# A change to a kernel

A Trainium2 kernel in Tile for eight cores. Each change is traced through the code before it is run; then its result is given, and at the end why.

## The inputs

From the reference program:

~~~python
kernel_name = 'mk_seq_postln_d1_jaxref_r4_920df3'
_drawn_inputs = setup_float32
def setup_float32(seed: int=0):
    np.random.seed(seed)
    _w = jnp.asarray
    def _L0_attn_setup():
        import jax, jax.numpy as jnp
        import numpy as np
        B, T, C, H = (2, 512, 256, 16)
        HS = C // H
        def _rope_cos_sin(t, hs):
            pos = jnp.arange(t, dtype=jnp.float32)[:, None]
            i = jnp.arange(1, hs // 2 + 1, dtype=jnp.float32)[None]
            theta = 1.0 / 10000.0 ** (2.0 * (i - 1.0) / hs)
            ang = pos * theta
            return (jnp.cos(ang), jnp.sin(ang))
        def _apply_rope(u, cos, sin):
            u2 = u.reshape(*u.shape[:-1], HS // 2, 2)
            x0, x1 = (u2[..., 0], u2[..., 1])
            c = cos[None, None]
            s = sin[None, None]
            r0 = x0 * c - x1 * s
            r1 = x0 * s + x1 * c
            return jnp.stack([r0, r1], axis=-1).reshape(u.shape)
        key = jax.random.key(0)
        ks = jax.random.split(key, 5)
        return {'x': jax.random.normal(ks[0], (B, T, C), dtype=jnp.float32), 'W_qkv': jax.random.normal(ks[1], (C, 3 * C), dtype=jnp.float32) * 0.02, 'b_qkv': jax.random.normal(ks[2], (3 * C,), dtype=jnp.float32) * 0.02, 'W_proj': jax.random.normal(ks[3], (C, C), dtype=jnp.float32) * 0.02, 'b_proj': jax.random.normal(ks[4], (C,), dtype=jnp.float32) * 0.02}
    _L0_attn_in = _L0_attn_setup()
    def _L0_ffn_setup():
        import jax, jax.numpy as jnp
        import numpy as np
        B, S, D = (4, 512, 256)
        E = 8
        DFF = 1024
        CAP_FACTOR = 1.25
        key = jax.random.key(0)
        ks = jax.random.split(key, 4)
        std_gate = float(np.sqrt(0.1 / D))
        inputs = jax.random.normal(ks[0], (B, S, D), dtype=jnp.float32)
        gate_w = jax.random.normal(ks[1], (E, D), dtype=jnp.float32) * std_gate
        w1 = jax.random.normal(ks[2], (E, D, DFF), dtype=jnp.float32) * (1.0 / np.sqrt(D))
        b1 = jnp.zeros((E, DFF), dtype=jnp.float32)
        w2 = jax.random.normal(ks[3], (E, DFF, D), dtype=jnp.float32) * (1.0 / np.sqrt(DFF))
        b2 = jnp.zeros((E, D), dtype=jnp.float32)
        return {'inputs': inputs, 'gate_w': gate_w, 'w1': w1, 'b1': b1, 'w2': w2, 'b2': b2}
    _L0_ffn_in = _L0_ffn_setup()
    _d = {'L0_attn_x': _L0_attn_in['x'], 'L0_attn_W_qkv': _L0_attn_in['W_qkv'], 'L0_attn_b_qkv': _L0_attn_in['b_qkv'], 'L0_attn_W_proj': _L0_attn_in['W_proj'], 'L0_attn_b_proj': _L0_attn_in['b_proj'], 'L0_ffn_gate_w': _L0_ffn_in['gate_w'], 'L0_ffn_w1': _L0_ffn_in['w1'], 'L0_ffn_b1': _L0_ffn_in['b1'], 'L0_ffn_w2': _L0_ffn_in['w2'], 'L0_ffn_b2': _L0_ffn_in['b2']}
    _x0 = _d['L0_attn_x']
    _d['L0_attn_x'] = jax.random.normal(jax.random.fold_in(jax.random.key(0), 1), (2, 2048, 256), dtype=_x0.dtype)
    del _x0
    return _d
def setup_float32(seed=0):
    import zlib
    import numpy as np
    out = dict(_drawn_inputs(seed))
    spreads = {'L0_ffn_b1': (0.0, 0.569), 'L0_ffn_b2': (0.0, 0.406)}
    factors = {'L0_attn_W_qkv': 6.14, 'L0_attn_b_qkv': 4.281, 'L0_attn_W_proj': 3.342}
    for name, (base, spread) in spreads.items():
        noise = np.random.default_rng([zlib.crc32(name.encode()), seed]).standard_normal(out[name].shape)
        drawn = base * np.exp(spread * noise) if base else spread * noise
        out[name] = jnp.asarray(drawn.astype(out[name].dtype))
    for name, factor in factors.items():
        out[name] = (out[name] * factor).astype(out[name].dtype)
    return out
def setup_inputs():
    return {k: jnp.asarray(v).astype(jnp.bfloat16) for k, v in setup_float32(0).items()}
~~~

## The kernel

This version passes the check below. Lines that stand in the diff are not repeated here, as marked.

~~~python
import contextlib
import numpy as np
import ml_dtypes
import concourse.bass as bass
import concourse.tile as tile
from concourse import mybir
F32 = mybir.dt.float32
BF = mybir.dt.bfloat16
H16 = mybir.dt.float16
U32 = mybir.dt.uint32
ALU = mybir.AluOpType
ACTF = mybir.ActivationFunctionType
# ... lines 13 to 18 stand in the diff
        "L0_attn_x": ("core_a", None, None),
        "L0_attn_W_qkv": (None, ("core_b", "hbm")),
        "L0_attn_b_qkv": (("core_b", "hbm"),),
    }
def _consts():
    p = np.arange(128)
    same = (p[:, None] // 32) == (p[None, :] // 32)
    fold = same & ((p[:, None] % 16) == (p[None, :] % 16))
    tri = p[None, :] >= p[:, None]
    bf = np.concatenate([np.eye(128), tri, np.ones((128, 128))], 1).astype(ml_dtypes.bfloat16)
    iota = np.broadcast_to(np.arange(512)[None, :], (128, 512))
    h16 = np.concatenate([fold, np.eye(128), np.ones((128, 128)), iota], 1).astype(np.float16)
    selc = p[:, None] == (32 * np.arange(4)[None, :] + 16)
    iop = p[:, None] + 128 * np.arange(4)[None, :]
    eoff = np.broadcast_to(SL * np.arange(8)[None, :] - 1, (128, 8))
    io8 = np.broadcast_to(np.arange(8)[None, :], (128, 8))
    f32 = np.concatenate([np.eye(128), selc, iop, eoff, io8], 1).astype(np.float32)
    t = np.arange(T, dtype=np.float32)
    i = np.arange(8, dtype=np.float32)
    theta = (1.0 / np.float32(10000.0) ** (2.0 * i / 16)).astype(np.float32)
    ang = t[None, :] * theta[:, None]
# ... lines 40 to 46 stand in the diff
    V, S, G, PE = nc.vector, nc.scalar, nc.gpsimd, nc.tensor
    x = ins["L0_attn_x"]
    out = outs[0]
    cb, ch, cf, ctab, clt = _consts()
    d_bf = nc.inline_tensor(cb, name="cst_bf")
    d_h = nc.inline_tensor(ch, name="cst_h")
    d_f = nc.inline_tensor(cf, name="cst_f")
    d_t = nc.inline_tensor(ctab, name="cst_t")
    d_lt = nc.inline_tensor(clt, name="cst_lt")
    with contextlib.ExitStack() as st:
        cp = st.enter_context(tc.sbuf_pool(name="cp", bufs=1))
        wp = st.enter_context(tc.sbuf_pool(name="wp", bufs=2))
        pp = st.enter_context(tc.sbuf_pool(name="pp", bufs=3))
        pq = st.enter_context(tc.sbuf_pool(name="pq", bufs=7))
        ps = st.enter_context(tc.psum_pool(name="ps", bufs=3))
        p1 = st.enter_context(tc.psum_pool(name="p1", bufs=1))
        def pS(shape, dt=F32, name="pS"):
            return ps.tile(shape, dt, name=name, tag="S")
        def pN(shape, dt=F32, name="pN"):
            return p1.tile(shape, dt, name=name, tag="N")
        kbf = cp.tile([128, 384], BF, name="kbf")
        kh = cp.tile([128, 384 + 512], H16, name="kh")
        kf = cp.tile([128, 128 + 4 + 4 + 8 + 8], F32, name="kf")
        tab = cp.tile([128, T], H16, name="tab")
        w = cp.tile([128, 3, 192], BF, name="w")
        V.memset(w[:, 2, :], 0.0)
        xb = cp.tile([128, 16, 256], BF, name="xb", tag="A")
        def load_x(c):
            nc.sync.dma_start(out=xb[:, 4 * c:4 * c + 4, :],
                              in_=x[0, 512 * c:512 * c + 512, :].rearrange("(t p) d -> p t d", p=128))
        def load_tab(c):
            nc.scalar.dma_start(out=tab[:, 512 * c:512 * c + 512], in_=d_t[:, 512 * c:512 * c + 512])
        load_x(0)
# ... lines 80 to 88 stand in the diff
        load_tab(1)
        load_tab(2)
        nc.sync.dma_start(out=kf[:], in_=d_f[:, :])
        identb, tri, onesb = kbf[:, 0:128], kbf[:, 128:256], kbf[:, 256:384]
        fold, identh, onesh, iota = kh[:, 0:128], kh[:, 128:256], kh[:, 256:384], kh[:, 384:]
        identf, selc, iop, eoff, io8 = kf[:, 0:128], kf[:, 128:132], kf[:, 132:136], kf[:, 136:144], kf[:, 144:152]
        wpj = cp.tile([128, 4, 272], BF, name="wpj")
        G.memset(wpj[:], 0.0)
        for h in range(4):
            nc.sync.dma_start(out=wpj[32 * h:32 * h + 16, :, 0:256],
                              in_=ins["L0_attn_W_proj"].rearrange("(g h d) c -> h d g c", h=4, d=16)[h])
        rows = cp.tile([1, 272], BF, name="rows")
        nc.sync.dma_start(out=rows[:, 0:256], in_=ins["L0_attn_b_proj"][:].unsqueeze(0))
        bpc = cp.tile([128, 2], BF, name="bpc")
        nc.sync.dma_start(out=bpc[:], in_=ins["L0_attn_b_proj"].rearrange("(k p) -> p k", p=128))
        b2r = cp.tile([8, 256], BF, name="b2r")
        nc.sync.dma_start(out=b2r[:], in_=ins["L0_ffn_b2"][:, :])
        gw = cp.tile([8, 256], BF, name="gw")
        nc.sync.dma_start(out=gw[:], in_=ins["L0_ffn_gate_w"][:, :])
        b1r = cp.tile([64, 128], BF, name="b1r")
        nc.sync.dma_start(out=b1r[:], in_=ins["L0_ffn_b1"].rearrange("e (k f) -> (e k) f", f=128))
        w1 = cp.tile([128, 8, 2, 1024], BF, name="w1")
        w2 = cp.tile([128, 8, 8, 256], BF, name="w2")
        for e in range(8):
# ... lines 113 to 120 stand in the diff
        eps = cp.tile([128, 1], F32, name="eps")
        G.memset(eps[:], 1e-5)
        S.activation(out=warm[:], in_=warm[:], func=ACTF.Exp)
        wv = w[:].rearrange("p k c -> p (k c)").rearrange("p (m c) -> p m c", c=48)
        wq = cp.tile([128, 3, 128], BF, name="wq")
        wk = cp.tile([128, 3, 128], BF, name="wk")
        for dst, o in ((wk, 16), (wq, 0)):
            dv = dst[:].rearrange("p k c -> p (k c)").rearrange("p (m c) -> p m c", c=32)
            V.tensor_copy(out=dv[:, :, 0:16], in_=wv[:, :, o:o + 16])
            d2 = dv[:, :, 16:32].rearrange("p m (i two) -> p m i two", two=2)
            s2 = wv[:, :, o:o + 16].rearrange("p m (i two) -> p m i two", two=2)
            V.tensor_scalar(out=d2[:, :, :, 0], in0=s2[:, :, :, 1], scalar1=-1.0, scalar2=None, op0=ALU.mult)
            V.tensor_copy(out=d2[:, :, :, 1], in_=s2[:, :, :, 0])
        wvv = cp.tile([128, 3, 64], BF, name="wvv")
        V.tensor_copy(out=wvv[:].rearrange("p k (h c) -> p (k h) c", c=16), in_=wv[:, :, 32:48])
        bps = pN([128, 512], name="bps")
        PE.matmul(bps[:, 0:1], lhsT=wq[0:1, 2, :], rhs=onesb[0:1, 0:1], start=True, stop=True)
        PE.matmul(bps[:, 1:2], lhsT=wk[0:1, 2, :], rhs=onesb[0:1, 0:1], start=True, stop=True)
        PE.matmul(bps[:, 64:128], lhsT=onesb[0:1, :], rhs=wvv[0:1, 2, :], start=True, stop=True)
        bcol = cp.tile([128, 128], F32, name="bcol")
        V.tensor_copy(out=bcol[:, 0:2], in_=bps[:, 0:2])
        V.tensor_copy(out=bcol[:, 64:128], in_=bps[:, 64:128])
        xT = cp.tile([128, 2, T], BF, name="xT", tag="B")
        tq = cp.tile([128, T], H16, name="tq")
        tk = cp.tile([128, T], H16, name="tk")
        kk = cp.tile([128, T], H16, name="kk")
        va = cp.tile([128, 16, 4, 32], H16, name="va")
        G.memset(va[:], 1.0)
        yn = cp.tile([128, T], H16, name="yn")
        def prep_x(c, tp=None):
            tp = pN([128, 2, 4, 128], BF, name="tp")[:] if tp is None else tp
# ... lines 152 to 163 stand in the diff
            cs = slice(512 * c, 512 * c + 512)
            kf_ = pN([128, 512], name="kf_")[:] if kf_ is None else kf_
            PE.matmul(kf_, lhsT=fold, rhs=tk[:, cs], start=True, stop=True)
            V.tensor_copy(out=kk[:, cs], in_=kf_)
# ... lines 168 to 174 stand in the diff
                            in0=vp[:].rearrange("p t (h d) -> p t h d", d=16),
                            in1=bcol[:, 64:128].rearrange("p (h d) -> p h d", d=16).unsqueeze(1).broadcast_to([128, 4, 4, 16]),
                            op=ALU.add)
        def first_prep():
            tps = pS([128, 2, 1024], BF, name="tps")
            qk = [pS([128, 2, 512], name="qk") for _ in range(2)]
# ... lines 181 to 189 stand in the diff
                self.c, self.O, self.n = c, None, 4 * c + 3
            def segs(self, k):
                d = 4 * self.c
                if k <= d:
                    return [(k, 0, 512, 0)], 512
                if k == d + 1:
                    return [(d + 1, 128, 384, 0), (d + 3, 384, 128, 384)], 512
                return [(d + 2, 256, 256, 0)], 256
            def score(self, k):
                c, d = self.c, 4 * self.c
                segs, wd = self.segs(k)
                sps = [pS([128, 2, 512], name="sp") for _ in range(2)]
                for h in range(4):
                    hs = slice(32 * h, 32 * h + 32)
                    for (j, qo, wid, col) in segs:
                        q0 = 512 * c + qo
                        PE.matmul(sps[h // 2][:, h % 2, col:col + wid], lhsT=kk[hs, 128 * j:128 * j + 128],
                                  rhs=tq[hs, q0:q0 + wid], start=True, stop=True)
                pts = []
                for sp in sps:
                    pt = pq.tile([128, 2, 512], BF, name="pt")
                    S.activation(out=pt[:, :, 0:wd], in_=sp[:, :, 0:wd], func=ACTF.Exp, scale=0.25)
                    for (j, qo, wid, col) in segs:
                        if j >= d:
                            m = pt[:, :, col:col + 128]
                            V.tensor_tensor(out=m, in0=m, in1=tri.unsqueeze(1).broadcast_to([128, 2, 128]), op=ALU.mult)
                    pts.append(pt)
                return pts
            def value(self, k, pts):
                if self.O is None:
                    self.O = p1.tile([128, 512], F32, name="O", tag="O")
                segs, _ = self.segs(k)
                for (j, qo, wid, col) in segs:
                    for h in range(4):
                        PE.matmul(self.O[32 * h:32 * h + 32, qo:qo + wid], lhsT=va[:, j, h, :],
                                  rhs=pts[h // 2][:, h % 2, col:col + wid], start=k == 0, stop=k == self.n - 1)
                if k == self.n - 1:
                    normalise(self.c, self.O)
        def attention(chunks, aux, after):
            steps = [(ch, k) for ch in chunks for k in range(ch.n)]
            pend = []
            for i in range(len(steps) + 2):
                if i < len(steps):
                    ch, k = steps[i]
                    pend.append((ch, k, ch.score(k)))
                if i >= 2:
                    ch, k, pts = pend.pop(0)
                    ch.value(k, pts)
                    if k == ch.n - 1:
                        for f in after.get(ch.c, ()):
                            f()
                for f in aux.get(i, ()):
                    f()
        def normalise(c, O):
            ot = wp.tile([128, 512], F32, name="ot")
            V.transpose(out=ot[:], in_=O[:])
            o3 = ot[:].rearrange("p (b r) -> p b r", r=32)
            rc = wp.tile([128, 16], F32, name="rc")
            V.reciprocal(out=rc[:], in_=o3[:, :, 16])
# ... lines 249 to 255 stand in the diff
        b1c = cp.tile([128, 8, 8], BF, name="b1c")
        G.memset(xid[:], 0.0)
        def setup_gate():
            tg = pN([128, 2, 8], BF, name="tg")
            for k in range(2):
                PE.transpose(tg[:, k, :], gw[:, 128 * k:128 * k + 128], identb[0:8, 0:8])
            V.tensor_copy(out=gT[:], in_=tg[:])
            for k in range(2):
                V.tensor_copy(out=xid[:, k, 128 * k:128 * k + 128], in_=identb)
                V.tensor_copy(out=xid[:, k, 256:264], in_=gT[:, k, :])
            tw = pN([128, 2, 4, 128], BF, name="tw")
            for k in range(2):
                for g in range(4):
                    PE.transpose(tw[:, k, g, :], wpj[:, g, 128 * k:128 * k + 128], identb)
            wT = wp.tile([128, 2, 4, 128], BF, name="wT")
            V.tensor_copy(out=wT[:], in_=tw[:])
            gp = pN([128, 64], name="gp")
            for g in range(4):
                for k in range(2):
                    PE.matmul(gp[:, 8 * g:8 * g + 8], lhsT=wT[:, k, g, :], rhs=gT[:, k, :], start=k == 0, stop=k == 1)
            for k in range(2):
                PE.matmul(gp[:, 32:40], lhsT=onesb, rhs=gT[:, k, :], start=k == 0, stop=k == 1)
            for k in range(2):
                PE.matmul(gp[0:1, 40:48], lhsT=bpc[:, k:k + 1], rhs=gT[:, k, :], start=k == 0, stop=k == 1)
            gp4 = gp[:, 0:32].rearrange("p (g e) -> p g e", g=4)
            V.tensor_copy(out=wpj[:, :, 256:264], in_=gp4)
            V.tensor_tensor(out=wpj[:, :, 264:272], in0=gp4, in1=wpj[:, :, 256:264], op=ALU.subtract)
            V.tensor_scalar(out=ngs[:], in0=gp[:, 32:40], scalar1=-1.0, scalar2=None, op0=ALU.mult)
            V.tensor_copy(out=rows[:, 256:264], in_=gp[0:1, 40:48])
            V.tensor_tensor(out=rows[:, 264:272], in0=gp[0:1, 40:48], in1=rows[:, 256:264], op=ALU.subtract)
        def setup_experts():
            tb = pN([128, 64], BF, name="tb")
            PE.transpose(tb[:], b1r[:], identb[0:64, 0:64])
            V.tensor_copy(out=b1c[:].rearrange("p a b -> p (a b)"), in_=tb[:])
        xr = cp.tile([128, 8, 2, 2, 128], BF, name="xr")
        def send_x():
            with tc.collective(replica_groups=ALL, shared_outs=[xr[:]], sems=1) as cc:
                tot = 0
                xv = xT[:].rearrange("p k (h s f) -> p k h s f", h=2, s=8)
                for k in range(2):
                    for o in range(2):
                        tot += cc.remote_dma_broadcast_einops(xr[:, :, k, o, :], xv[:, k, o], remote_sem=cc.sems[0],
                                                              rearrange="R p S f -> S p R f")
                cc.wait_inc(cc.sems[0], tot, acquire=[xr[:]])
        recv = [cp.tile([128, 8, 128], H16, name=f"recv{o}") for o in range(2)]
        def send_y(o):
            with tc.collective(replica_groups=ALL, shared_outs=[recv[o][:]], sems=1) as cc:
                inc = cc.remote_dma_broadcast_einops(
                    recv[o][:], yn[:, 1024 * o:1024 * o + 1024].rearrange("p (s f) -> p s f", s=8),
                    remote_sem=cc.sems[0], rearrange="R p S f -> S p R f")
                cc.wait_inc(cc.sems[0], inc, acquire=[recv[o][:]])
        x1 = cp.tile([128, 2, 2, 256], F32, name="x1")
        x1h = cp.tile([128, 2, 2, 256], H16, name="x1h")
        mask = cp.tile([128, 2, 2, 8], BF, name="mask")
        incl = cp.tile([128, 2, 2, 8], F32, name="incl")
        cnt = cp.tile([128, 2, 2, 8], F32, name="cnt")
        pr = cp.tile([128, 2, 2], F32, name="pr")
        slot = cp.tile([128, 2, 2], F32, name="slot")
        def small(shape, dt, name):
            return wp.tile(shape, dt, name=name)
        def rstd_of(mv, n):
            r = small([128, n], F32, "rstd")
# ... lines 318 to 351 stand in the diff
            for b in range(2):
                V.max_with_indices(out_max=mx[:, b, :], out_indices=ix[:, b, :], in_=lg[:, b, :])
# ... lines 354 to 375 stand in the diff
            for b in range(2):
# ... lines 377 to 413 stand in the diff
                    e = 2 * q + i
                    hp = ptile("hp").rearrange("p (f s) -> p f s", f=8)
                    for f in range(8):
                        for k in range(2):
                            PE.matmul(hp[:, f, :], lhsT=w1[:, e, k, 128 * f:128 * f + 128], rhs=xs[:, k, SL * e:SL * e + SL],
                                      start=k == 0, stop=k == 1)
                    hT = pp.tile([128, 8, SL], BF, name="hT")
# ... lines 421 to 445 stand in the diff
            call = cp.tile([128, 8, 32], F32, name="call")
            with tc.collective(replica_groups=ALL, shared_outs=[call[:]], sems=1) as cc:
# ... lines 448 to 464 stand in the diff
            V.scalar_tensor_tensor(out=rk[:], in0=rk[:], scalar=float(CAP) + 0.5, in1=pr[:], op0=ALU.is_lt, op1=ALU.mult)
        fo = cp.tile([128, 2, 2, 256], BF, name="fo")
        def finish(o, aps):
            mv = small([128, 2, 2], F32, "mvf")
            z = small([128, 2, 256], F32, "zf")
            for b in range(2):
                V.scalar_tensor_tensor(out=z[:, b, :], in0=aps[b], scalar=rk[:, b, o:o + 1], in1=x1[:, b, o, :],
                                       op0=ALU.mult, op1=ALU.add)
                s6 = small([128, 6], F32, "s6f")
                V.bn_stats(out=s6[:], in_=z[:, b, :])
                V.bn_aggr(out=mv[:, b, :], in_=s6[:])
            rstd = rstd_of(mv, 2)
            for b in range(2):
                V.tensor_scalar(out=fo[:, b, o, :], in0=z[:, b, :], scalar1=mv[:, b, 0:1], scalar2=rstd[:, b:b + 1],
                                op0=ALU.subtract, op1=ALU.mult)
            every = cp.tile([128, 2, 8, 256], BF, name="every", tag="AB"[o])
            with tc.collective(replica_groups=ALL, shared_outs=[every[:]], sems=1) as cc:
                inc = cc.remote_dma_broadcast_einops(every[:], fo[:, :, o, :], remote_sem=cc.sems[0],
# ... lines 483 to 490 stand in the diff
        def sbank(name):
            if not left:
                t3 = pS([128, 2, 512], name=name)
                left.extend(t3[:, i, :] for i in range(2))
# ... lines 495 to 522 stand in the diff
~~~

## The check

Each version is built for the chip and then run in the instruction-level simulator with its race detector on. The run must end, and the outputs must be finite and agree with the reference within bounds. A version can fail by a data race, a semaphore race, a deadlock, NaN or inf, wrong values, a read of memory that it has not written, or a refusal by the build. The simulator fills memory that was never written with NaN and refuses most reads of bytes that still belong to an earlier tile. Tile gives a tile its slot at its first write; tiles of one tag take their slots in the order in which the code first writes them, while other ready work may be reordered; a deadlock over slots is found when the kernel is built.

## Change 1, to the kernel above

~~~diff
--- before.py
+++ after.py
@@ -13,6 +13,7 @@
 AX = mybir.AxisListType
 ALL = [list(range(8))]
 T, C, NE, DFF, CAP = 2048, 256, 8, 1024, 640
+POS = {0: 0, 3: 1, 1: 2, 2: 3}
 SL = 64
 def input_shard_spec():
     return {
@@ -40,7 +41,8 @@
     cs = np.repeat(np.cos(ang), 2, axis=0)
     sn = np.repeat(np.sin(ang), 2, axis=0)
     tab = np.tile(np.concatenate([cs, sn], 0), (4, 1)).astype(np.float16)
-    lt = (np.arange(8)[None, :] < np.arange(8)[:, None]).astype(np.float32)
+    start = np.array([[128 * c + (1024 if c >= 4 else 0), 512 + 128 * c] for c in range(8)])
+    lt = (start[None, None] < start.T[:, :, None, None].transpose(1, 0, 2, 3)).astype(np.float32).reshape(8, 32)
     return bf, h16, f32, tab, lt
 def kernel(tc, ins, outs):
     nc = tc.nc
@@ -80,9 +82,9 @@
         nc.scalar.dma_start(out=kbf[:], in_=d_bf[:, :])
         nc.sync.dma_start(out=w[:, 0:2, :], in_=ins["L0_attn_W_qkv"].rearrange("(k p) c -> p k c", p=128))
         nc.sync.dma_start(out=w[0:1, 2, :], in_=ins["L0_attn_b_qkv"][:].unsqueeze(0))
-        load_x(3)
         load_tab(0)
         nc.scalar.dma_start(out=kh[:], in_=d_h[:, :])
+        load_x(3)
         load_tab(3)
         load_x(1)
         load_x(2)
@@ -113,8 +115,8 @@
             nc.sync.dma_start(out=w1[:, e], in_=ins["L0_ffn_w1"][e].rearrange("(k p) f -> p k f", p=128))
             nc.sync.dma_start(out=w2[:, e], in_=ins["L0_ffn_w2"][e].rearrange("(k p) d -> p k d", p=128))
         pid = nc.sync.partition_id()
-        ltt = cp.tile([128, 8], F32, name="ltt")
-        nc.sync.dma_start(out=ltt[:], in_=d_lt[bass.ds(pid, 1), :].broadcast_to([128, 8]))
+        ltt = cp.tile([128, 32], F32, name="ltt")
+        nc.sync.dma_start(out=ltt[:], in_=d_lt[bass.ds(pid, 1), :].broadcast_to([128, 32]))
         warm = cp.tile([128, 1], F32, name="warm")
         G.memset(warm[:], 0.0)
         S.preload_act_table_set("natural_log_exp_and_others")
@@ -152,12 +154,12 @@
             for k in range(2):
                 for t in range(4):
                     PE.transpose(tp[:, k, t, :], xb[:, 4 * c + t, 128 * k:128 * k + 128], identb)
-            V.tensor_copy(out=xT[:, :, 512 * c:512 * c + 512], in_=tp.rearrange("p k t q -> p k (t q)"))
+            V.tensor_copy(out=xT[:, :, 512 * POS[c]:512 * POS[c] + 512], in_=tp.rearrange("p k t q -> p k (t q)"))
         def prep_q(c, dst, ww, bi, q=None):
-            cs = slice(512 * c, 512 * c + 512)
+            cs, xs_ = slice(512 * c, 512 * c + 512), slice(512 * POS[c], 512 * POS[c] + 512)
             q = pN([128, 512], name="q")[:] if q is None else q
             for k in range(2):
-                PE.matmul(q, lhsT=ww[:, k, :], rhs=xT[:, k, cs], start=k == 0, stop=k == 1)
+                PE.matmul(q, lhsT=ww[:, k, :], rhs=xT[:, k, xs_], start=k == 0, stop=k == 1)
             V.scalar_tensor_tensor(out=dst[:, cs], in0=q, scalar=bcol[:, bi:bi + 1], in1=tab[:, cs],
                                    op0=ALU.add, op1=ALU.mult)
         def prep_f(c, kf_=None):
@@ -168,7 +170,7 @@
         def prep_v(c):
             vp = pN([128, 4, 64], name="vp")
             for t in range(4):
-                ts = slice(512 * c + 128 * t, 512 * c + 128 * t + 128)
+                ts = slice(512 * POS[c] + 128 * t, 512 * POS[c] + 128 * t + 128)
                 for k in range(2):
                     PE.matmul(vp[:, t, :], lhsT=xT[:, k, ts], rhs=wvv[:, k, :], start=k == 0, stop=k == 1)
             V.tensor_tensor(out=va[:, 4 * c:4 * c + 4, :, 0:16],
@@ -181,9 +183,8 @@
             t4 = tps[:].rearrange("p a (k t q) -> p a k t q", k=2, t=4)
             prep_x(0, t4[:, 0])
             prep_q(0, tk, wk, 1, qk[0][:, 0, :])
-            prep_x(3, t4[:, 1])
+            prep_q(0, tq, wq, 0, qk[1][:, 0, :])
             prep_f(0, qk[0][:, 1, :])
-            prep_q(3, tq, wq, 0, qk[1][:, 0, :])
             prep_v(0)
         class Chunk:
             def __init__(self, c):
@@ -249,7 +250,7 @@
             yt = wp.tile([128, 512], H16, name="yt")
             V.tensor_tensor(out=yt[:].rearrange("p (b r) -> p b r", r=32), in0=o3,
                             in1=rc[:].unsqueeze(2).broadcast_to([128, 16, 32]), op=ALU.mult)
-            V.transpose(out=yn[:, 512 * c:512 * c + 512], in_=yt[:])
+            V.transpose(out=yn[:, 512 * POS[c]:512 * POS[c] + 512], in_=yt[:])
         gT = cp.tile([128, 2, 8], BF, name="gT")
         ngs = cp.tile([128, 8], F32, name="ngs")
         xid = cp.tile([128, 2, 264], BF, name="xid")
@@ -318,34 +319,46 @@
             S.activation(out=r[:], in_=mv[:, :, 1], func=ACTF.Ln, bias=eps[:])
             S.activation(out=r[:], in_=r[:], func=ACTF.Exp, scale=-0.5)
             return r
-        def gate(o, ptile):
+        def moe(o, ptile, keep):
             mv = small([128, 2, 2], F32, "mv")
             lg = small([128, 2, 8], F32, "lg")
             zs = []
-            def proj(b):
-                pj = ptile("pj")
+            pjs = {}
+            def proj_x(b):
+                pj = pjs[b] = ptile("pj")
                 PE.matmul(pj[:, 0:264], lhsT=onesb[0:1, :], rhs=rows[0:1, 0:264], start=True, stop=False)
                 PE.matmul(pj[:, 256:264], lhsT=onesb[0:1, :], rhs=rows[0:1, 264:272], start=False, stop=False)
                 for k in range(2):
                     PE.matmul(pj[:, 0:264], lhsT=xr[:, 4 * b, k, o, :], rhs=xid[:, k, :], start=False, stop=False)
+            def proj_y(b):
+                pj = pjs[b]
                 for g in range(4):
                     PE.matmul(pj[:, 0:264], lhsT=recv[o][:, 4 * b + g, :], rhs=wpj[:, g, 0:264], start=False, stop=False)
                     PE.matmul(pj[:, 256:264], lhsT=recv[o][:, 4 * b + g, :], rhs=wpj[:, g, 264:272], start=False, stop=g == 3)
-                if o == 1:
+                if keep:
+                    z = pj
+                else:
                     z = small([128, 264], F32, "z")
                     V.tensor_copy(out=z[:], in_=pj[:, 0:264])
                     z = z[:]
-                else:
-                    z = pj
                 zs.append(z)
                 s6 = small([128, 6], F32, "s6")
                 V.bn_stats(out=s6[:], in_=z[:, 0:256])
                 V.bn_aggr(out=mv[:, b, :], in_=s6[:])
                 V.scalar_tensor_tensor(out=lg[:, b, :], in0=ngs[:], scalar=mv[:, b, 0:1], in1=z[:, 256:264],
                                        op0=ALU.mult, op1=ALU.add)
-            proj(0)
-            proj(1)
-            rstd = rstd_of(mv, 2)
+            if keep:
+                proj_x(0)
+                proj_x(1)
+                yield
+                proj_y(0)
+                proj_y(1)
+                yield
+            else:
+                for b in range(2):
+                    proj_x(b)
+                    proj_y(b)
+                    yield
             mx = small([128, 2, 8], F32, "mx")
             ix = small([128, 2, 8], U32, "ix")
             ixf = small([128, 2], F32, "ixf")
@@ -354,22 +367,39 @@
             V.tensor_copy(out=ixf[:], in_=ix[:, :, 0])
             for b in range(2):
                 V.tensor_scalar(out=mask[:, b, o, :], in0=io8, scalar1=ixf[:, b:b + 1], scalar2=None, op0=ALU.is_equal)
-            for b in range(2):
-                V.tensor_scalar(out=x1[:, b, o, :], in0=zs[b][:, 0:256], scalar1=mv[:, b, 0:1], scalar2=rstd[:, b:b + 1],
-                                op0=ALU.subtract, op1=ALU.mult)
-                V.tensor_copy(out=x1h[:, b, o, :], in_=x1[:, b, o, :])
+            rstd = rstd_of(mv, 2)
             ip = pN([128, 3, 2, 8], name="ip")
             mk = mask[:, :, o, :]
+            PE.matmul(ip[:, 2], lhsT=tri, rhs=mk, start=True, stop=False)
+            PE.matmul(ip[:, 2, 1], lhsT=onesb, rhs=mask[:, 0, o, :], start=False, stop=True)
             PE.matmul(ip[:, 0], lhsT=tri, rhs=mk, start=True, stop=True)
             PE.matmul(ip[:, 1], lhsT=onesb, rhs=mk, start=True, stop=True)
-            PE.matmul(ip[:, 2], lhsT=tri, rhs=mk, start=True, stop=False)
-            PE.matmul(ip[:, 2, 1], lhsT=onesb, rhs=mask[:, 0, o, :], start=False, stop=True)
             tmp = small([128, 2, 8], F32, "tmp")
             V.tensor_tensor(out=tmp[:], in0=ip[:, 2], in1=eoff.unsqueeze(1).broadcast_to([128, 2, 8]), op=ALU.add)
             V.tensor_tensor(out=tmp[:], in0=tmp[:], in1=mk, op=ALU.mult)
             V.tensor_reduce(out=slot[:, :, o], in_=tmp[:], axis=AX.X, op=ALU.add)
+            oh = small([128, 2, 512], H16, "oh")
+            for b in range(2):
+                V.tensor_scalar(out=oh[:, b, :], in0=iota, scalar1=slot[:, b, o:o + 1], scalar2=None, op0=ALU.is_equal)
+            for b in range(2):
+                V.tensor_scalar(out=x1h[:, b, o, :], in0=zs[b][:, 0:256], scalar1=mv[:, b, 0:1], scalar2=rstd[:, b:b + 1],
+                                op0=ALU.subtract, op1=ALU.mult)
             V.tensor_copy(out=cnt[:, :, o, :], in_=ip[:, 1])
             V.tensor_copy(out=incl[:, :, o, :], in_=ip[:, 0])
+            yield
+            xs = small([128, 2, 512], H16, "xs")
+            for k in range(2):
+                dp = ptile("dp")
+                for b in range(2):
+                    PE.matmul(dp, lhsT=x1h[:, b, o, 128 * k:128 * k + 128], rhs=oh[:, b, :], start=b == 0, stop=b == 1)
+                if keep and k == 1:
+                    S.copy(out=xs[:, k, :], in_=dp)
+                else:
+                    V.tensor_copy(out=xs[:, k, :], in_=dp)
+                yield
+            for b in range(2):
+                V.tensor_scalar(out=x1[:, b, o, :], in0=zs[b][:, 0:256], scalar1=mv[:, b, 0:1], scalar2=rstd[:, b:b + 1],
+                                op0=ALU.subtract, op1=ALU.mult)
             sh = small([128, 2, 8], F32, "sh")
             V.tensor_tensor(out=sh[:], in0=lg[:], in1=mx[:, :, 0:1].broadcast_to([128, 2, 8]), op=ALU.subtract)
             ex = small([128, 2, 8], F32, "ex")
@@ -377,37 +407,26 @@
                 S.activation(out=ex[:, b, :], in_=sh[:, b, :], func=ACTF.Exp, scale=rstd[:, b:b + 1])
             V.tensor_reduce(out=pr[:, :, o], in_=ex[:], axis=AX.X, op=ALU.add)
             V.reciprocal(out=pr[:, :, o], in_=pr[:, :, o])
-        def dispatch(o, ptile):
-            oh = small([128, 2, 512], H16, "oh")
-            for b in range(2):
-                V.tensor_scalar(out=oh[:, b, :], in0=iota, scalar1=slot[:, b, o:o + 1], scalar2=None, op0=ALU.is_equal)
-            xs = small([128, 2, 512], H16, "xs")
-            for k in range(2):
-                dp = ptile("dp")
+            def routes():
+                dg = small([128, 2, 128], H16, "dg")
                 for b in range(2):
-                    PE.matmul(dp, lhsT=x1h[:, b, o, 128 * k:128 * k + 128], rhs=oh[:, b, :], start=b == 0, stop=b == 1)
-                if k == 0 or o == 1:
-                    V.tensor_copy(out=xs[:, k, :], in_=dp)
-                else:
-                    S.copy(out=xs[:, k, :], in_=dp)
-            dg = small([128, 2, 128], H16, "dg")
-            for b in range(2):
-                V.tensor_scalar(out=dg[:, b, :], in0=identh, scalar1=slot[:, b, o:o + 1], scalar2=None, op0=ALU.mult)
-            sp2 = pN([128, 256], name="sp2")
-            PE.matmul(sp2[:], lhsT=onesh, rhs=dg[:].rearrange("p t q -> p (t q)"), start=True, stop=True)
-            srow = small([128, 256], H16, "srow")
-            V.tensor_copy(out=srow[:], in_=sp2[:])
+                    V.tensor_scalar(out=dg[:, b, :], in0=identh, scalar1=slot[:, b, o:o + 1], scalar2=None, op0=ALU.mult)
+                sp2 = pN([128, 256], name="sp2")
+                PE.matmul(sp2[:], lhsT=onesh, rhs=dg[:].rearrange("p t q -> p (t q)"), start=True, stop=True)
+                srow = small([128, 256], H16, "srow")
+                V.tensor_copy(out=srow[:], in_=sp2[:])
+                for q in range(4):
+                    V.tensor_scalar(out=ohT[:, q, :], in0=srow[:], scalar1=iop[:, q:q + 1], scalar2=None, op0=ALU.is_equal)
+                mp = pN([8, 2, 128], BF, name="mp")
+                for b in range(2):
+                    PE.transpose(mp[:, b, :], mask[:, b, o, :], identb)
+                V.tensor_copy(out=mT[:], in_=mp[:])
             ohT = small([128, 4, 256], BF, "ohT")
-            for q in range(4):
-                V.tensor_scalar(out=ohT[:, q, :], in0=srow[:], scalar1=iop[:, q:q + 1], scalar2=None, op0=ALU.is_equal)
-            mp = pN([8, 2, 128], BF, name="mp")
-            for b in range(2):
-                PE.transpose(mp[:, b, :], mask[:, b, o, :], identb)
             mT = small([8, 2, 128], BF, "mT")
-            V.tensor_copy(out=mT[:], in_=mp[:])
-            return xs, ohT, mT
-        def ffn(o, xs, ptile):
             ys = small([128, 4, 256], BF, "ys")
+            if not keep:
+                routes()
+                yield
             for q in range(4):
                 hTs = []
                 for i in range(2):
@@ -421,25 +440,34 @@
                     V.tensor_tensor(out=hT[:], in0=hp, in1=b1c[:, e, :].unsqueeze(2).broadcast_to([128, 8, SL]), op=ALU.add)
                     V.tensor_scalar(out=hT[:], in0=hT[:], scalar1=0.0, scalar2=None, op0=ALU.max)
                     hTs.append(hT)
+                    yield
+                if keep and q == 1:
+                    routes()
                 yp = ptile("yp")
                 for k in range(8):
                     for i in range(2):
                         PE.matmul(yp[SL * i:SL * i + SL, 0:256], lhsT=hTs[i][:, k, :], rhs=w2[:, 2 * q + i, k, :],
                                   start=k == 0, stop=k == 7)
-                if o == 1:
+                    if k == 3:
+                        yield
+                if keep:
+                    S.copy(out=ys[:, q, :], in_=yp[:, 0:256])
+                else:
                     V.tensor_copy(out=ys[:, q, :], in_=yp[:, 0:256])
-                else:
-                    S.copy(out=ys[:, q, :], in_=yp[:, 0:256])
-            return ys
-        def combine(o, ys, ohT, mT, ptile):
-            aps = []
+                yield
             for b in range(2):
                 ap_ = ptile("ap_")
                 PE.matmul(ap_[:, 0:256], lhsT=mT[:, b, :], rhs=b2r[:], start=True, stop=False)
                 for q in range(4):
                     PE.matmul(ap_[:, 0:256], lhsT=ohT[:, q, 128 * b:128 * b + 128], rhs=ys[:, q, :], start=False, stop=q == 3)
-                aps.append(ap_)
-            return aps
+                if keep:
+                    aps[o].append(ap_[:, 0:256])
+                else:
+                    V.tensor_copy(out=sbA[:, b, :], in_=ap_[:, 0:256])
+                    aps[o].append(sbA[:, b, :])
+                yield
+        aps = [[], []]
+        sbA = cp.tile([128, 2, 256], F32, name="sbA")
         base = cp.tile([128, 2, 2, 8], F32, name="base")
         rk = cp.tile([128, 2, 2], F32, name="rk")
         def counts():
@@ -448,17 +476,18 @@
                 inc = cc.remote_dma_broadcast_einops(call[:], cnt[:].rearrange("p b o e -> p (b o e)"), remote_sem=cc.sems[0],
                                                      repeat="R p f -> S p R f")
                 cc.wait_inc(cc.sems[0], inc, acquire=[call[:]])
-            wt = cp.tile([128, 8, 32], F32, name="wt")
-            V.tensor_tensor(out=wt[:], in0=call[:], in1=ltt[:].unsqueeze(2).broadcast_to([128, 8, 32]), op=ALU.mult)
-            bf = base[:].rearrange("p b o e -> p (b o e)")
-            V.tensor_reduce(out=bf, in_=wt[:].rearrange("p c x -> p x c"), axis=AX.X, op=ALU.add)
-            tot = cp.tile([128, 32], F32, name="tot")
-            V.tensor_reduce(out=tot[:, 0:24], in_=call[:, :, 0:24].rearrange("p c x -> p x c"), axis=AX.X, op=ALU.add)
-            for s in range(3):
-                n = 3 - s
-                V.tensor_tensor(out=bf[:, 8 * s + 8:32].rearrange("p (a e) -> p a e", e=8),
-                                in0=bf[:, 8 * s + 8:32].rearrange("p (a e) -> p a e", e=8),
-                                in1=tot[:, 8 * s:8 * s + 8].unsqueeze(1).broadcast_to([128, n, 8]), op=ALU.add)
+            cv = call[:].rearrange("p c (b o e) -> p c b o e", b=2, o=2)
+            lv = ltt[:].rearrange("p (q c o) -> p q c o", q=2, o=2)
+            wt = cp.tile([128, 2, 8, 2, 8], F32, name="wt")
+            for q in range(2):
+                for b in range(2):
+                    V.tensor_tensor(out=wt[:, b], in0=cv[:, :, b], op=ALU.mult,
+                                    in1=lv[:, q].unsqueeze(3).broadcast_to([128, 8, 2, 8]))
+                    V.tensor_reduce(out=base[:, b, q, :], in_=wt[:, b].rearrange("p c o e -> p e (c o)"), axis=AX.X, op=ALU.add)
+            tot = cp.tile([128, 8], F32, name="tot")
+            G.tensor_copy(out=wt[:, 0], in_=cv[:, :, 0])
+            V.tensor_reduce(out=tot[:], in_=wt[:, 0].rearrange("p c o e -> p e (c o)"), axis=AX.X, op=ALU.add)
+            V.tensor_tensor(out=base[:, 1], in0=base[:, 1], in1=tot[:].unsqueeze(1).broadcast_to([128, 2, 8]), op=ALU.add)
             V.tensor_tensor(out=base[:], in0=base[:], in1=incl[:], op=ALU.add)
             V.tensor_tensor(out=base[:], in0=base[:], in1=mask[:], op=ALU.mult)
             V.tensor_reduce(out=rk[:], in_=base[:], axis=AX.X, op=ALU.add)
@@ -483,8 +512,11 @@
                                                      repeat="R p b f -> S p b R f")
                 cc.wait_inc(cc.sems[0], inc, acquire=[every[:]])
             for b in range(2):
-                nc.sync.dma_start(out=out[b, 1024 * o:1024 * o + 1024, :].rearrange("(r p) d -> p r d", p=128),
-                                  in_=every[:, b])
+                if o == 1:
+                    nc.sync.dma_start(out=out[b, 512:1536, :].rearrange("(r p) d -> p r d", p=128), in_=every[:, b])
+                else:
+                    nc.sync.dma_start(out=out[b, 0:512, :].rearrange("(r p) d -> p r d", p=128), in_=every[:, b, 0:4])
+                    nc.sync.dma_start(out=out[b, 1536:2048, :].rearrange("(r p) d -> p r d", p=128), in_=every[:, b, 4:8])
         def nbank(name):
             return pN([128, 512], name=name)[:]
         left = []
@@ -495,28 +527,25 @@
             return left.pop(0)
         P = lambda f, *a: (lambda: f(*a))
         first_prep()
+        mA = moe(0, nbank, False)
+        nA = P(next, mA, None)
         with tc.manual_schedule(engines={mybir.EngineType.PE}):
-            attention([Chunk(3), Chunk(2), Chunk(1), Chunk(0)], {
-                0: [P(prep_x, 1)], 1: [P(prep_q, 1, tk, wk, 1)], 2: [P(prep_f, 1)], 3: [P(prep_v, 1)],
-                4: [P(prep_x, 2)], 5: [P(prep_q, 2, tk, wk, 1)], 6: [P(prep_f, 2)], 7: [P(prep_v, 2)],
-                8: [P(prep_q, 3, tk, wk, 1), send_x], 9: [P(prep_f, 3)], 10: [P(prep_v, 3)],
-                12: [P(prep_q, 2, tq, wq, 0)], 14: [P(prep_q, 1, tq, wq, 0)], 16: [P(prep_q, 0, tq, wq, 0)],
-                18: [setup_gate], 22: [setup_experts],
-            }, {2: [P(send_y, 1)], 0: [P(send_y, 0)]})
-        gate(1, nbank)
-        xsA, ohA, mA = dispatch(1, nbank)
-        ysA = ffn(1, xsA, nbank)
-        apA = combine(1, ysA, ohA, mA, sbank)
-        sbA = cp.tile([128, 2, 256], F32, name="sbA")
-        for b in range(2):
-            V.tensor_copy(out=sbA[:, b, :], in_=apA[b][:, 0:256])
-        left.clear()
-        gate(0, sbank)
-        counts()
-        xsB, ohB, mB = dispatch(0, sbank)
-        left.clear()
-        ysB = ffn(0, xsB, sbank)
-        finish(1, [sbA[:, b, :] for b in range(2)])
-        left.clear()
-        apB = combine(0, ysB, ohB, mB, sbank)
-        finish(0, [apB[b][:, 0:256] for b in range(2)])
+            attention([Chunk(0), Chunk(3), Chunk(2), Chunk(1)], {
+                0: [P(prep_x, 3)], 1: [P(prep_q, 3, tq, wq, 0)],
+                2: [P(prep_x, 1)], 3: [P(prep_q, 1, tk, wk, 1)], 4: [P(prep_f, 1)], 5: [P(prep_v, 1)],
+                6: [P(prep_x, 2)], 7: [P(prep_q, 2, tk, wk, 1)], 8: [P(prep_f, 2)], 9: [P(prep_v, 2)],
+                10: [P(prep_q, 3, tk, wk, 1), send_x], 11: [P(prep_f, 3)], 12: [P(prep_v, 3)],
+                14: [P(prep_q, 2, tq, wq, 0)], 16: [P(prep_q, 1, tq, wq, 0)],
+                17: [setup_experts], 18: [setup_gate],
+                **{i: [nA] for i in range(24, 38)},
+            }, {3: [P(send_y, 0)], 1: [P(send_y, 1)]})
+            for _ in mA:
+                pass
+            mB = moe(1, sbank, True)
+            for i in range(3):
+                next(mB)
+            counts()
+            for _ in mB:
+                pass
+        finish(0, aps[0])
+        finish(1, aps[1])
~~~

### Trace

1. The hunks, in order.
 - `POS` maps chunks 0,3,1,2 to column blocks 0..3.
 - `lt` becomes an [8,32] table and `ltt` a [128,32] tile.
 - `load_x(3)` is issued later.
 - `prep_x`, `prep_q`, `prep_v` and `normalise` index xT and yn through `POS`.
 - `first_prep` now prepares tq chunk 0.
 - `gate`, `dispatch`, `ffn` and `combine` merge into the generator `moe`, touching tags N and S, pool wp, and mask, slot, cnt, incl, pr, x1, x1h.
 - `counts` gets new weighting over wt, tot, base, rk, pr.
 - `finish` gets new output rows.
 - The driver reorders the chunks, interleaves `mA`, advances `mB` by three and calls `counts()`.

2. Is the table shaped and valued correctly? `start` is [8,2]; `start[None,None]` is [1,1,8,2]; the transposed term is [8,2,1,1]. The comparison is [8,2,8,2], reshaped to [8,32] in order (rank; q, c, o), which `lv = ... "p (q c o)"` undoes. Half 0 holds chunk 0 (rows 0..511) for ranks 0..3 and chunk 3 for ranks 4..7: rank 4 gives 128·4+1024 = 1536. Half 1 starts at 512+128c. `finish` writes r 0..3 of half 0 to rows 0:512, r 4..7 to 1536:2048, and half 1 to 512:1536. All agree.

3. Does each attention step find its inputs? Chunk 0 has n=3 (steps 0..2), chunk 3 n=15 (3..17), chunk 2 n=11 (18..28), chunk 1 n=7 (29..35); the loop runs i=0..37.
 - First trips: `first_prep` supplies kk, tq and va for chunk 0.
 - Step 3 needs tq chunk 3; `prep_x(3)` is at 0 and `prep_q(3, tq, ...)` at 1.
 - Middle: step 7 (k=4) needs kk chunk 1, from `prep_f` at 4. Step 11 (k=8) needs chunk 2, from 8. Step 15 (k=12) needs chunk 3, from 11. Values trail by two steps, with `prep_v` at 5, 9 and 12.
 - Step 18 needs tq chunk 2, from 14; step 29 needs tq chunk 1, from 16.
 These are ordinary tile dependencies, written before they are read.

4. Do the sends read finished data? `send_x` at 10 follows the last `prep_x` at 6. Chunk 3's last value is at i=19, so `send_y(0)` reads yn columns 0:1024, which are chunks 0 and 3. Chunk 1 ends at i=37, and `send_y(1)` reads chunks 2 and 1. `mA` starts at i=24, after `send_y(0)` and `setup_gate` (18), so `recv[0]`, `rows` and the last columns of `wpj` have writers in code order.

5. Can tag N, with one slot, be held by two live tiles in `mA`? From i=24 until it is drained, only `mA` uses it. pj is copied to z before the next pj; ip is read before the first `yield` after it; dp, sp2, mp, hp and yp each have their reader before the next tile's first write. The yield inside yp at k==3 lets in only S and O tiles. The last aux preparation using N is at 18. No cycle appears.

6. Does the reordered `ip` lose a partial sum? The third block is opened and completed first, then `ip[:, 0]` starts. The Trainium skill's PSUM page says a starting matmul clears status bits over the bank and not data, and the completed block accumulates no further, so its values stay. In `mB`, `proj_x(0)` and `proj_x(1)` leave two groups open together, but `sbank` hands out t3[:,0] and t3[:,1], 2 KiB each, in separate banks.

7. Can tag S, three slots, stall in `mB`? Tile 1 holds both pj, tile 2 both dp, tile 3 both hp of q=0. Tile 4 can take the slot of tile 1, whose last readers are the x1 writes, which stand before hp in code. Later tiles follow likewise; tile 9 holds both ap_. That closes.

8. New operands in `counts`: wt is 2·8·2·8 = 256 floats, the same 1024 bytes as before. cv[:, :, b] and the broadcast lv[:, q] both have shape [128,8,2,8]. `G.tensor_copy` works on SBUF tiles wt and call, so the GpSimd restriction on PSUM is not touched. The overwrite of wt[:,0] comes after its reduction and is a tracked dependency.

9. Who writes what `counts` reads, before it reads it? Its inputs are cnt, incl, mask, call, ltt and pr; its last line is `V.scalar_tensor_tensor(out=rk[:], in0=rk[:], ... in1=pr[:], op0=ALU.is_lt, op1=ALU.mult)`. pr[:] covers both halves. The driver runs `for i in range(3): next(mB)` first. Counting yields with keep true: trip 1 ends after the two `proj_x`; trip 2 after the two `proj_y`; trip 3 runs mx, mask, ip, slot, oh, x1h, cnt and incl and ends at the yield after `V.tensor_copy(out=incl[:, :, o, :], ...)`. So cnt, incl and mask are complete for both halves.

10. And pr? Its writers are `V.tensor_reduce(out=pr[:, :, o], ...)` and `V.reciprocal(out=pr[:, :, o], ...)`, which stand after the dp loop. That loop has two more yields (fourth and fifth), then x1, sh and ex. For o=0, `mA` has been drained, so pr[:, :, 0] is written. For o=1, the writers are traced only in `for _ in mB`, after `counts()`. Could the scheduler move the read later? The read is traced first, so the later write is a write-after-read and must wait for it. Is pr filled earlier? It is a plain `cp.tile([128, 2, 2], F32, name="pr")` with no memset, and no other line writes it. In the earlier code `gate(0, sbank)` and `gate(1, nbank)` had both finished before `counts()`.

11. What does the read meet? Bytes of pr's own slot that nothing has ever written, which the simulator fills with NaN. The comparison result, 0 or 1, times NaN is NaN, so rk[:, :, 1] would be NaN, and `finish(1, ...)` uses `rk[:, b, o:o + 1]` as a scalar into z and the output rows 512..1535.

12. Weighing: layout, chunk order, PSUM reuse and collective order all close. The read of pr[:, :, 1] before its first write is fixed by code order on every schedule and every core. The forecast is a failure at that read of never-written memory; the same fault would otherwise appear as NaN in rk and the second half of the output.

Verdict before the run: it reads memory that it has not written, or goes out of bounds (chance of passing: 3 in 100).

### Result

The version read memory that it had not written, or went out of bounds.

~~~text
concourse.bass_interp.WorkerFailure: Worker process crashed during simulation: 1 (exit code 1), 2 (exit code 1), 3 (exit code 1), 4 (exit code 1), 5 (exit code 1), 8 (exit code 1)
Worker 1 raised RuntimeError: Attempt to read data for sbuf tensor pr_213 (id: 45) accessed memory that's partially uninitialized
(The other workers' errors are in this exception's `raised`, and on stderr.)
~~~

## Trying a fix

Steps 9 to 11 found it. The message's sbuf tensor pr_213 is `pr`, and "partially uninitialized" is its half o=1, read by `in1=pr[:]` in `counts()` after three advances of `mB`. The `rk` line must follow both halves' writers, without advancing `mB` further before the counts exchange.

~~~diff
--- before.py
+++ after.py
@@ -492,5 +492,4 @@
             V.tensor_tensor(out=base[:], in0=base[:], in1=mask[:], op=ALU.mult)
             V.tensor_reduce(out=rk[:], in_=base[:], axis=AX.X, op=ALU.add)
-            V.scalar_tensor_tensor(out=rk[:], in0=rk[:], scalar=float(CAP) + 0.5, in1=pr[:], op0=ALU.is_lt, op1=ALU.mult)
         fo = cp.tile([128, 2, 2, 256], BF, name="fo")
         def finish(o, aps):
@@ -548,4 +547,5 @@
             for _ in mB:
                 pass
+        V.scalar_tensor_tensor(out=rk[:], in0=rk[:], scalar=float(CAP) + 0.5, in1=pr[:], op0=ALU.is_lt, op1=ALU.mult)
         finish(0, aps[0])
         finish(1, aps[1])
~~~

By the new place of the line, `mA` and `mB` are both drained, so `pr` is whole; `rk` already holds the ranks from `counts()`, and only `finish` reads it later. No tile, slot or semaphore is added. The remaining risk is a fault the early stop hid, in the slots of tag S, the new count weights or the final collectives. The recount of these found none, so a pass is likely. Chance of passing: 85 in 100.

The patched version passed the check.

The run confirms that the fault is gone and that no second one hid behind it in the simulator; the patched version was not run on a chip. The patch cures: the moved line reads `pr` after `mB` is drained. The line reads both halves, so `finish(0, aps[0])` waits for `pr[:, :, 1]` too. A form per half inside `finish` would need only its own half.

## Why change 1 failed

The deciding rule is the check's: a VectorE read of SBUF bytes that no instruction has written is refused. Tile keeps a later write behind an earlier read, so it cannot supply the value that the read lacked. Before the change, `gate(1, nbank)` and `gate(0, sbank)` both ran to their end before `counts()`, which protected the same line.

A chip would be harmed too: by code order `rk[:, :, 1]` would be formed from stale bytes and scale the expert output in rows 512 to 1535 (not run).

The trace in hindsight. The forecast was right, and by the true cause. Steps 9 and 10 decided it, and both hold. The recounts agree: 3+15+11+7 = 36 attention steps plus 2, 18 `sbank` halves in `mB` making 9 tiles, and 256 floats in `wt`. The trace named no second fault, and the patched version's pass showed none. That version keeps the layout, chunk order and slot use that steps 2 to 8 closed, and its pass agrees with them in the simulator. The NaN of step 11 was not reached, since the read itself was refused.

To carry over. When straight-line stages become a generator that is advanced a fixed number of times, count which yield each `next` stops at, and check every tile read by the code called in between, slice by slice, against the writes reached so far.
